# Start-up of the stencil constants on the PE and Vector engines, with reordered GpSimd work and a hoisted Vector ending

A Trainium2 kernel in raw Bass, reviewed for correctness before it was run.

## The reference

~~~python
import numpy as np
import jax
import jax.numpy as jnp
def _softmax(x, axis=-1):
    return jax.nn.softmax(x, axis=axis)
def _gelu(x):
    return jax.nn.gelu(x, approximate=True)
def _silu(x):
    return jax.nn.silu(x)
def _sigmoid(x):
    return jax.nn.sigmoid(x)
def _layernorm(x, axis=-1, eps=1e-05):
    m = jnp.mean(x, axis=axis, keepdims=True)
    v = jnp.var(x, axis=axis, keepdims=True)
    return (x - m) / jnp.sqrt(v + eps)
def _scatter_add(tgt, idx, src, axis=0):
    return tgt.at[idx].add(src)
def _segment_sum(src, seg, n):
    return jax.ops.segment_sum(src, seg, n)
kernel_name = 'mk_cond_resid_d2_seqx_r2_80887e'
def setup_inputs(seed: int=0):
    np.random.seed(seed)
    _w = jnp.asarray
    def _rec_inputs():
        import jax
        import jax.numpy as jnp
        _rk = jax.random.key(seed)
        x = 0.5 + 0.2887 * jax.random.normal(jax.random.fold_in(_rk, 1), (2, 2048, 512), jnp.float32)
        _lenS = 2048 - jax.random.randint(jax.random.fold_in(_rk, 7), (2,), 0, max(1, 2048 // 4) + 1, jnp.int32)
        _lenS2 = 2048 - jax.random.randint(jax.random.fold_in(_rk, 8), (2,), 0, max(1, 2048 // 4) + 1, jnp.int32)
        condB_zX = jax.random.uniform(jax.random.fold_in(_rk, 11), (2,), jnp.float32, 0.0, 0.983423)
        condB_zY = jax.random.uniform(jax.random.fold_in(_rk, 12), (2,), jnp.float32, 0.0, 0.979075)
        condB_zR = jax.random.uniform(jax.random.fold_in(_rk, 13), (2,), jnp.float32, 0.0, 0.9968)
        itok_B_0_2 = jax.random.randint(jax.random.fold_in(_rk, 14), (2,), 0, 3, jnp.int32)
        return (x, condB_zX, condB_zY, condB_zR, itok_B_0_2)
    x, condB_zX, condB_zY, condB_zR, itok_B_0_2 = _rec_inputs()
    def _L0_cond_setup():
        import jax, jax.numpy as jnp
        import numpy as np
        key = jax.random.key(seed)
        k1, k2, k3, k4 = jax.random.split(key, 4)
        B, H, W = (64, 512, 512)
        return {'y': jax.random.uniform(k1, (B, H, W), dtype=jnp.float32), 'zX': jax.random.uniform(k2, (B, 1), dtype=jnp.float32), 'zY': jax.random.uniform(k3, (B, 1), dtype=jnp.float32), 'zR': jax.random.uniform(k4, (B, 1), dtype=jnp.float32), 'dx': 1, 'dy': 1}
    _L0_cond_all = _L0_cond_setup()
    _L0_cond_in = {k: v for k, v in _L0_cond_all.items() if k in ()}
    del _L0_cond_all
    def _L1_cond_setup():
        import jax, jax.numpy as jnp
        import numpy as np
        NEG_INF = -1e+30
        key = jax.random.key(seed)
        k1, k2, k3, k4, k5 = jax.random.split(key, 5)
        B, S, D, A = (16, 512, 512, 128)
        hidden = jax.random.normal(k1, (B, S, D), dtype=jnp.float32)
        W1 = jax.random.normal(k2, (D, A), dtype=jnp.float32) / np.sqrt(D)
        b1 = jax.random.normal(k3, (A,), dtype=jnp.float32) * 0.01
        v = jax.random.normal(k4, (A,), dtype=jnp.float32) / np.sqrt(A)
        prompt_type_ids = jax.random.randint(k5, (B,), 0, 3, dtype=jnp.int32)
        return {'hidden': hidden, 'W1': W1, 'b1': b1, 'v': v, 'prompt_type_ids': prompt_type_ids}
    _L1_cond_all = _L1_cond_setup()
    _L1_cond_in = {k: v for k, v in _L1_cond_all.items() if k in ('W1', 'b1', 'v')}
    del _L1_cond_all
    return {'x': x, 'condB_zX': condB_zX, 'condB_zY': condB_zY, 'condB_zR': condB_zR, 'itok_B_0_2': itok_B_0_2, 'L1_cond_W1': _L1_cond_in['W1'], 'L1_cond_b1': _L1_cond_in['b1'], 'L1_cond_v': _L1_cond_in['v']}
def reference(x, condB_zX, condB_zY, condB_zR, itok_B_0_2, L1_cond_W1, L1_cond_b1, L1_cond_v):
    import jax
    import jax.numpy as jnp
    def _L0_cond_ref(y, zX, zY, zR, dx, dy):
        import jax, jax.numpy as jnp
        import numpy as np
        yp_x = jnp.pad(y, ((0, 0), (0, 0), (1, 1)), mode='reflect')
        lap_x = (yp_x[:, :, :-2] - 2.0 * y + yp_x[:, :, 2:]) / (dx * dx)
        yp_y = jnp.pad(y, ((0, 0), (1, 1), (0, 0)), mode='reflect')
        lap_y = (yp_y[:, :-2, :] - 2.0 * y + yp_y[:, 2:, :]) / (dy * dy)
        du_dt = zX[:, :, None] * lap_x + zY[:, :, None] * lap_y + zR[:, :, None] * y * (1.0 - y)
        return du_dt
    def _L1_cond_ref(hidden, W1, b1, v, prompt_type_ids):
        import jax, jax.numpy as jnp
        import numpy as np
        NEG_INF = -1e+30
        B, S, D = hidden.shape
        attn_in = jnp.tanh(jnp.einsum('bsd,da->bsa', hidden, W1) + b1)
        scores = jnp.einsum('bsa,a->bs', attn_in, v)
        idx = jnp.arange(S)
        j = idx[:, None]
        l = idx[None, :]
        prefix_m = l <= j
        postfix_m = l >= j
        cloze_m = l != j
        pt = prompt_type_ids[:, None, None]
        mask = jnp.where(pt == 0, prefix_m[None], jnp.where(pt == 1, postfix_m[None], cloze_m[None]))
        masked_scores = jnp.where(mask, scores[:, None, :], NEG_INF)
        p = jax.nn.softmax(masked_scores, axis=-1)
        cnt = jnp.sum(mask, axis=-1).astype(hidden.dtype)
        pooled = jnp.einsum('bjl,bld->bjd', p, hidden) / cnt[..., None]
        return pooled
    x = x + _L0_cond_ref(x, condB_zX[:, None], condB_zY[:, None], condB_zR[:, None], 1, 1)
    x = x + _L1_cond_ref(x, L1_cond_W1, L1_cond_b1, L1_cond_v, itok_B_0_2)
    return x
_drawn_inputs = setup_inputs
def setup_inputs(seed=0):
    import zlib
    import numpy as np
    out = dict(_drawn_inputs(seed))
    spreads = {}
    factors = {}
    for name, (base, spread) in spreads.items():
        noise = np.random.default_rng([zlib.crc32(name.encode()), seed]).standard_normal(out[name].shape)
        drawn = base * np.exp(spread * noise) if base else spread * noise
        out[name] = jnp.asarray(drawn.astype(out[name].dtype))
    for name, factor in factors.items():
        out[name] = (out[name] * factor).astype(out[name].dtype)
    return out
~~~

## The kernel before

This version passed the check below.

Parts that the change does not touch are left out, as marked.

~~~python
from contextlib import ExitStack
import concourse.bass as bass
from concourse import mybir
NB = 2
S = 2048
D = 512
A = 128
P = 128
DC = D // P
R = P - 2
KG = 8
GB = 4
FULL = 2 * KG
REST = S - FULL * R
HALF = P // 2
PAIRS = NB * KG + 1
LAST = NB * FULL
TILES = LAST + 1
BIG = 1.0e30
V_MAX = 20.0
CLAMP = 80.0
XS = 4
OS = 6
NS = 4
TYPES = 3
HALVES = (slice(0, D // 2), slice(D // 2, D))
ORDER = (0, 2, 1, 3)
FIRST = 1
ASIDE = (3,) + tuple(range(5, 17))
def build(nc, x, zX, zY, zR, itok, W1, b1, v, out):
    f32, i32 = mybir.dt.float32, mybir.dt.int32
    ALU, ACT = mybir.AluOpType, mybir.ActivationFunctionType
    ctx = ExitStack()
    with ctx:
        def sb(name, shape, dt=f32):
            return ctx.enter_context(nc.sbuf_tensor(name, shape, dt))
        def pb(name, shape):
            return ctx.enter_context(nc.psum_tensor(name, shape, f32))
        def sem(name):
            return ctx.enter_context(nc.semaphore(name))
        X1 = sb("X1", [P, TILES, D])
        xin = sb("xin", [P, XS, 2, D])
        XT = sb("XT", [P, S])[:, :]
# ... lines 44 to 48 left out
        hTz = sb("hTz", [A, P])
        M4 = sb("M4", [P, 2, GB, P])
        Mz = sb("Mz", [P, P])
        ident = sb("ident", [P, P])
        offd = sb("offd", [P, P])
        tri = sb("tri", [P, 3, P])
        maskT = sb("maskT", [P, 2, P])
        triC = sb("triC", [P, 2, P])
# ... lines 57 to 61 left out
        vb = sb("vb", [A, 2])
        zrow = sb("zrow", [1, 3, NB])
        vabs = sb("vabs", [A, 1])
        z = sb("z", [P, 3, 3])
        cdia = sb("cdia", [P, 3])
        nzR = sb("nzR", [P, 3])
        one = sb("one", [P, 1])
        spare = sb("spare", [P, 1])
# ... lines 70 to 84 left out
        fasti = sb("fasti", [P, 1], i32)
        srow = xin[:, 0:2, :, :].rearrange("p a b d -> p (a b d)")
        w0 = xin[:, 2:4, :, :].rearrange("p a b d -> p (a b d)")
        w1 = x1T[:, 0, :, :].rearrange("p c t -> p (c t)")
        w2 = x1T[:, 1, :, :].rearrange("p c t -> p (c t)")
        wgt = lr[:, 0:2, :, :].rearrange("p a b d -> p (a b d)")
        den = sq[:, 0:2, :, :].rearrange("p a b d -> p (a b d)")
        tb = lr[:, 2, :, :].rearrange("p a (k d) -> p (a k) d", d=P)
        tbm = sq[:, 2, 0, 0:P]
        ab = sb("ab", [P, 4, S])
        near = ab[:, 0:NS, :].rearrange("p s (q h d) -> p s q h d", q=2, h=2)
        mF = sb("mF", [P, R + FULL * R])
        mB = sb("mB", [P, S + 1])
        nat = outs[:, 0:4, :].rearrange("p (h a) (k d) -> p h (a k) d", h=2, d=P)
        natm = outs[:, 4, 0:P]
        xps = pb("xps", [P, 2, D])
        tps = pb("tps", [P, 2, D])
        U = pb("U", [P, 2, D])
        hps = pb("hps", [P, D])
        sps = pb("sps", [P, D])
        LC, LN = 64, 128
        unit = hTz[0:1, :]
        rows = M4[0:1, 1, 0:2, :]
        zall, col = sps[:, 256:262], tps[:, 0, 0:2]
        total, tall = sps[:, 264:265], sps[:, 265:267]
        s_x = [[sem(f"s_x_slot{k}_{h}") for h in range(2)] for k in range(XS)]
        s_small = sem("s_small")
        s_ti = sem("s_ti")
        s_w = sem("s_w")
        s_rows = sem("s_rows")
        s_zall = sem("s_zall")
        s_col = sem("s_col")
        s_vb = sem("s_vb")
        s_tf = sem("s_tf")
        s_tok = sem("s_tok")
        s_set = sem("s_set")
        s_z = sem("s_z")
        s_zlast = sem("s_zlast")
        s_cz2 = sem("s_cz2")
        s_one = sem("s_one")
        s_con = sem("s_con")
        s_pat = sem("s_pat")
        s_scl = sem("s_scl")
        s_nscl = sem("s_nscl")
        s_msk = sem("s_msk")
        s_pool = sem("s_pool")
        s_tri = sem("s_tri")
        s_vabs = sem("s_vabs")
        s_v1 = sem("s_v1")
        s_ty = sem("s_ty")
        s_bia = sem("s_bia")
        s_fast = sem("s_fast")
        s_sq = sem("s_sq")
        s_lr = sem("s_lr")
        s_A = sem("s_A")
# ... lines 140 to 180 left out
        def tiles_of(p):
            return (2 * p,) if p == PAIRS - 1 else (2 * p, 2 * p + 1)
        def kind(p):
            return 2 if p == PAIRS - 1 else p % 2
        def turned_as(i):
            return (i + FIRST) % 2 if i < 2 else i
# ... lines 187 to 211 left out
        def loads_of(p, h):
            if p == PAIRS - 1:
                return 4 if h == 0 else 0
            return 3 if p < NB and h == 0 else 1
        def loaded(p, h):
            return 16 * sum(loads_of(q, h) for q in range(p % XS, p + 1, XS))
        def near_loaded(p):
            return 16 * sum(6 if q == PAIRS - 1 else 4 for q in ASIDE if q <= p and (aside(q) - aside(p)) % NS == 0)
        def stored(q):
            return 16 * (len(range(q, TILES, OS)) + (1 if LAST % OS == q else 0))
        @block.sync
        def _(sp):
            def load(p):
                to = xin[:, p % XS, :, :]
                if p >= XS:
# ... lines 227 to 230 left out
                    else:
                        sp.wait_ge(s_sq, inside(q))
                        sp.wait_ge(s_A, inside(q))
                if p == PAIRS - 1:
                    for n in range(NB):
                        at = HALF * n
# ... lines 237 to 247 left out
            def load_near(p):
# ... lines 249 to 251 left out
                to, done = near[:, m % NS, :, :, :], s_near[m % NS]
                if p == PAIRS - 1:
                    for n in range(NB):
                        at = HALF * n
# ... lines 256 to 264 left out
            def store(j):
# ... lines 266 to 270 left out
                else:
                    n, r = place(i)
                    sp.dma_start(out[n, r:r + R, :], src[1:R + 1, :]).then_inc(s_store[j % OS], 16)
            sp.dma_start(zrow[:, 1, :], zY.rearrange("(o n) -> o n", o=1)).then_inc(s_small, 16)
            sp.dma_start(zrow[:, 2, :], zR.rearrange("(o n) -> o n", o=1)).then_inc(s_small, 16)
            load(0)
            load(1)
# ... lines 278 to 285 left out
            for k in range(KG):
                j = GB * (k - 1)
                for h in range(2):
                    p = 2 * k + 2 * XS - 1 + h
                    if p < PAIRS:
                        load(p)
                    if p in ASIDE:
# ... lines 293 to 304 left out
        def _(act):
            act.dma_start(zrow[:, 0, :], zX.rearrange("(o n) -> o n", o=1)).then_inc(s_small, 16)
            act.dma_start(rows[:, 0, :], v.rearrange("(o a) -> o a", o=1)).then_inc(s_rows, 16)
            act.dma_start(rows[:, 1, :], b1.rearrange("(o a) -> o a", o=1)).then_inc(s_rows, 16)
            act.dma_start(ti[:, :], itok.rearrange("(o n) -> o n", o=1)).then_inc(s_ti, 16)
            act.wait_ge(s_one, 1)
            nc.scalar.activation(spare[:, :], one[:, :], ACT.Exp)
            def squared_first():
# ... lines 313 to 322 left out
            def factor_of_x(p):
# ... lines 324 to 331 left out
                nc.scalar.activation(home(p)[:, 0:w, :], xin[:, p % XS, 0:w, :], ACT.Identity,
                                     bias=cdia[:, n:n + 1], scale=nzR[:, n:n + 1]).then_inc(s_u, 1)
            def keep_x1T(i):
                k = i // GB
# ... lines 336 to 362 left out
            def exp_last():
                act.wait_ge(s_s, KG + 1)
                nc.scalar.activation(e[:, LAST:TILES], sps[:, LAST:TILES], ACT.Exp,
                                     bias=bia[:, 1:2], scale=scl[:, 1:2]).then_inc(s_e, 1)
            def weights(k, which=range(GB)):
# ... lines 368 to 372 left out
                for m in which:
                    i = in_order(GB * k + m)
                    nc.scalar.activation(M4[:, k % 2, i - GB * k, :], maskT[:, 0, :], ACT.Copy, scale=e[:, i:i + 1]).then_inc(s_M, 1)
            def weights_last():
                act.wait_ge(s_e, KG + 1)
                nc.scalar.activation(Mz[:, :], maskT[:, 1, :], ACT.Copy, scale=e[:, LAST:TILES]).then_inc(s_M, 1)
            def counted(k):
# ... lines 380 to 382 left out
                for h in range(2):
                    i = GB * k + h
                    nc.scalar.activation(sps[:, LN + i:LN + i + 3:2], sps[:, LC + i:LC + i + 3:2], ACT.Copy,
                                         scale=cnt[:, 2 * k + h:2 * k + h + 1]).then_inc(s_lc, 1)
            def carry(j):
# ... lines 388 to 403 left out
            def halves():
                act.wait_ge(s_tri, 2)
                each = zall.rearrange("p (q n) -> p q n", n=NB)
                for n in range(NB):
                    half = slice(HALF * n, HALF * (n + 1))
                    nc.scalar.activation(z[half, :, 2:3], each[half, :, n:n + 1], ACT.Copy).then_inc(s_zlast, 1)
            def halves_taken():
                act.wait_ge(s_zlast, 2)
                to = cdia[:, 2:3]
                nc.scalar.activation(nzR[:, 2:3], z[:, 2, 2:3], ACT.Copy, scale=-1.0).then_inc(s_cz2, 1)
                nc.scalar.activation(to, z[:, 0, 2:3], ACT.Identity, bias=one[:, 0:1], scale=-2.0).then_inc(s_cz2, 1)
                act.wait_ge(s_cz2, 2)
# ... lines 416 to 438 left out
            for k in range(KG):
# ... lines 440 to 446 left out
                if k >= 1:
# ... lines 448 to 450 left out
                    carry(j + 1)
                if 2 * k + 4 in ASIDE and 2 * k + 4 < PAIRS - 1:
                    factor_of_x(2 * k + 4)
                if 2 * k + 6 < PAIRS and 2 * k + 6 not in ASIDE:
                    squared(2 * k + 6)
                exp(k)
# ... lines 457 to 466 left out
                elif k + 1 < KG:
                    if 2 * k + 4 == PAIRS - 1:
                        factor_of_x(PAIRS - 1)
                    carry(j + 2)
                    carry(j + 3)
                    counted(k)
                    if 2 * k + 5 < PAIRS:
                        factor_of_x(2 * k + 5)
                    weights(k)
# ... lines 476 to 508 left out
            with act.Else():
                act.nop()
        @block.gpsimd
        def _(pool):
            seq = [0]
            def link(ins):
                seq[0] += 1
                ins.then_inc(s_pool, 1)
                pool.wait_ge(s_pool, seq[0])
            def left_right_first():
                src, to = xin[:, 0, :, :], lr[:, 0, :, :]
                for h, s_done in ((FIRST, s_lr0), (1 - FIRST, s_lr)):
                    x_there(pool, 0, h)
                    pool.tensor_tensor(to[:, h, 0:D:D - 1], src[:, h, 1:D - 1:D - 3], src[:, h, 1:D - 1:D - 3], ALU.add)
                    pool.tensor_tensor(to[:, h, 1:D - 1], src[:, h, 0:D - 2], src[:, h, 2:D], ALU.add).then_inc(s_done, 1)
            def left_right(p):
                w = len(tiles_of(p))
                src, to = xin[:, p % XS, 0:w, :], lr[:, p % 3, 0:w, :]
                for h in range(w):
                    x_there(pool, p, h)
                if p >= 3:
                    pool.wait_ge(s_ev, p - 2)
                pool.tensor_tensor(to[:, :, 0:D:D - 1], src[:, :, 1:D - 1:D - 3], src[:, :, 1:D - 1:D - 3], ALU.add)
                pool.tensor_tensor(to[:, :, 1:D - 1], src[:, :, 0:D - 2], src[:, :, 2:D], ALU.add).then_inc(s_lr, 1)
            def above_below(p):
                m = aside(p)
                w = len(tiles_of(p))
                pool.wait_ge(s_near[m % NS], near_loaded(p))
                pool.wait_ge(s_ev, p - 2)
                pool.tensor_tensor(sq[:, p % 3, 0:w, :], near[:, m % NS, 0, 0:w, :], near[:, m % NS, 1, 0:w, :], ALU.add).then_inc(s_ud, 1)
            def local(p):
                left_right(p)
                if p in ASIDE:
                    above_below(p)
            pool.memset(one[:, :], 1.0).then_inc(s_one, 1)
            pool.memset(unit, 1.0).then_inc(s_one, 1)
            link(pool.memset(scl[:, 0:1], 1.0))
            link(pool.affine_select(out=scl[:, 0:1], in_=scl[:, 0:1], compare_op=ALU.is_ge, fill=0.0, base=R,
                                    pattern=[[0, 1]], channel_multiplier=-1))
            link(pool.memset(scl[0:1, 0:1], 0.0))
            link(pool.iota(cnti[:, 0:FULL], pattern=[[R, FULL]], base=0, channel_multiplier=1))
            link(pool.iota(cnti[:, FULL:FULL + 2], pattern=[[-HALF, 2]], base=FULL * R, channel_multiplier=1))
            pool.nop().then_inc(s_pat, 1)
            pool.wait_ge(s_set, 1)
            link(pool.affine_select(out=ident[:, :], in_=ident[:, :], compare_op=ALU.not_equal, fill=1.0, base=0,
                                    pattern=[[-1, P]], channel_multiplier=1))
            pool.wait_ge(s_set, 2)
            for side in (1, -1):
                link(pool.affine_select(out=offd[:, :], in_=offd[:, :], compare_op=ALU.not_equal, fill=1.0, base=side,
                                        pattern=[[-1, P]], channel_multiplier=1))
            pool.nop().then_inc(s_con, 1)
            pool.wait_ge(s_set, 3)
            for q in range(2):
                link(pool.affine_select(out=maskT[:, q, :], in_=maskT[:, q, :], compare_op=ALU.is_ge, fill=0.0, base=0,
                                        pattern=[[1, P]], channel_multiplier=-1))
            def masks():
                link(pool.memset(maskT[0:HALF, 1, HALF:P], 0.0))
                link(pool.tensor_copy(triC[:, :, :], maskT[:, :, :]))
                link(pool.memset(triC[0:1, :, 1:P], 0.0))
                link(pool.memset(triC[HALF:HALF + 1, 1, HALF + 1:P], 0.0))
                link(pool.tensor_copy(maskT[:, 0, 0:1], scl[:, 0:1]))
                link(pool.memset(maskT[0:1, 0, 0:1], 1.0))
                pool.nop().then_inc(s_msk, 1)
            def sums(k):
                for h in range(2):
                    pool.wait_ge(s_e, k + 1)
                    pool.wait_ge(s_cs, 2 * k + h + 1)
                    q = 2 * k + h
                    pool.tensor_tensor(cs[:, :, q + 1], cs[:, :, q], e[:, GB * k + h:GB * k + h + 3:2], ALU.add).then_inc(s_cs, 1)
            masks()
            left_right_first()
            for p in range(1, 5):
                local(p)
            for k in range(KG):
                if 2 * k + 5 < PAIRS:
                    local(2 * k + 5)
                sums(k)
                if 2 * k + 6 < PAIRS:
                    local(2 * k + 6)
        @block.vector
        def _(dve):
            vec = nc.vector
            def chain(s):
                seq = [0]
                def link(ins):
                    seq[0] += 1
                    ins.then_inc(s, 1)
                    dve.wait_ge(s, seq[0])
                return link
            link = chain(s_dve)
            glink = [chain(s) for s in s_dg]
            def settings():
                vec.memset(ident[:, :], 0.0).then_inc(s_set, 1)
                vec.memset(offd[:, :], 0.0).then_inc(s_set, 1)
                vec.memset(maskT[:, :, :], 1.0).then_inc(s_set, 1)
                link(vec.memset(scl[:, 1:2], 0.0))
                for n in range(NB):
                    link(vec.memset(scl[HALF * n:HALF * n + REST, 1:2], 1.0))
                    link(vec.memset(scl[HALF * n:HALF * n + 1, 1:2], 0.0))
                    link(vec.memset(scl[HALF * n + REST:HALF * n + REST + 1, 1:2], 1.0))
                link(vec.memset(onesC[:, :, :], 0.0))
                vec.memset(cs[:, :, 0:1], 0.0).then_inc(s_cs, 1)
                dve.wait_ge(s_pat, 1)
                vec.nop().then_inc(s_scl, 1)
                for q, (a, b) in enumerate(((1, P), (1, HALF), (HALF + 1, P))):
                    link(vec.tensor_copy(onesC[:, q, a:b], scl[:, 0:1].to_broadcast([P, b - a])))
                link(vec.tensor_copy(cnt[:, :], cnti[:, :]))
                link(vec.tensor_copy(cnt[HALF:P, FULL:FULL + 1], cnt[HALF:P, FULL + 1:FULL + 2]))
                vec.memset(cnt[0:1, :], 1.0).then_inc(s_msk, 1)
            def constants():
                dve.wait_ge(s_zall, 1)
                vec.tensor_copy(z[:, :, 0:2], zall.rearrange("p (q n) -> p q n", n=NB)).then_inc(s_z, 1)
                dve.wait_ge(s_z, 1)
                to = cdia[:, 0:2]
                link(vec.scalar_tensor_tensor(out=to, in0=zall[:, 0:2], scalar=-2.0, in1=z[:, 2, 0:2], op0=ALU.mult, op1=ALU.add))
                link(vec.scalar_tensor_tensor(out=to, in0=zall[:, 2:4], scalar=-2.0, in1=to, op0=ALU.mult, op1=ALU.add))
                dve.wait_ge(s_con, 1)
            def diagonals():
                to = cdia[:, 0:2]
                link(vec.tensor_scalar(to, zall[:, 4:6], 1.0, None, ALU.add))
                link(vec.scalar_tensor_tensor(out=to, in0=zall[:, 0:2], scalar=-2.0, in1=to, op0=ALU.mult, op1=ALU.add))
                link(vec.scalar_tensor_tensor(out=to, in0=zall[:, 2:4], scalar=-2.0, in1=to, op0=ALU.mult, op1=ALU.add))
            def tridiagonal(n):
                by = U[:, 0, n * P:(n + 1) * P]
                if n == 0:
                    link(vec.scalar_tensor_tensor(out=by, in0=ident[:, :], scalar=cdia[:, n:n + 1], in1=ident[:, :],
                                                  op0=ALU.mult, op1=ALU.add))
                else:
                    link(vec.tensor_scalar(by, ident[:, :], cdia[:, n:n + 1], None, ALU.mult))
                vec.scalar_tensor_tensor(out=tri[:, n, :], in0=offd[:, :], scalar=z[:, 1, n:n + 1], in1=by,
                                         op0=ALU.mult, op1=ALU.add).then_inc(s_tri, 1)
            def evict_first():
                for h, s_in, s_two, s_sum, s_part, s_done in ((FIRST, s_A0, s_sq0, s_lr0, s_sqd0, s_ev0),
                                                              (1 - FIRST, s_A, s_sq, s_lr, s_sqd, s_ev)):
                    dve.wait_ge(s_in, 1)
                    dve.wait_ge(s_two, 1)
                    vec.scalar_tensor_tensor(out=xps[:, h, :], in0=sq[:, 0, h, :], scalar=nzR[:, 0:1], in1=xps[:, h, :],
                                             op0=ALU.mult, op1=ALU.add).then_inc(s_part, 1)
                    dve.wait_ge(s_part, 1)
                    dve.wait_ge(s_sum, 1)
                    vec.scalar_tensor_tensor(out=X1[:, h, :], in0=lr[:, 0, h, :], scalar=z[:, 0, 0:1], in1=xps[:, h, :],
                                             op0=ALU.mult, op1=ALU.add).then_inc(s_done, 1)
            def evict(p):
                w, n, to = len(tiles_of(p)), kind(p), home(p)[:, 0:len(tiles_of(p)), :]
                if p in ASIDE:
                    m = aside(p)
                    dve.wait_ge(s_u, m)
                    if n == 2:
                        dve.wait_ge(s_cz2, 4)
                    vec.tensor_tensor(to, to, xin[:, p % XS, 0:w, :], ALU.mult).then_inc(s_ux, 1)
                    dve.wait_ge(s_ux, m)
                    dve.wait_ge(s_ud, m)
                    vec.scalar_tensor_tensor(out=to, in0=sq[:, p % 3, 0:w, :], scalar=z[:, 1, n:n + 1], in1=to,
                                             op0=ALU.mult, op1=ALU.add).then_inc(s_vert, 1)
                    dve.wait_ge(s_vert, m)
                else:
                    m = inside(p)
                    dve.wait_ge(s_A, m)
                    dve.wait_ge(s_sq, m)
                    vec.scalar_tensor_tensor(out=to, in0=sq[:, p % 3, 0:w, :], scalar=nzR[:, n:n + 1], in1=to,
                                             op0=ALU.mult, op1=ALU.add).then_inc(s_sqd, 1)
                    dve.wait_ge(s_sqd, m)
# ... lines 671 to 673 left out
            def decision():
                dve.wait_ge(s_v1, 1)
                dve.wait_ge(s_ty, 1)
                vec.tensor_copy(tf[:, :], tall).then_inc(s_tok, 1)
                link(vec.tensor_scalar(f[:, 0:1], tall[:, 0:1], 0.0, None, ALU.is_equal))
                link(vec.tensor_scalar(f[:, 1:2], tall[:, 1:2], 0.0, f[:, 0:1], ALU.is_equal, ALU.mult))
                vec.tensor_scalar(fasti[:, :], total, V_MAX, f[:, 1:2], ALU.is_le, ALU.mult).then_inc(s_fast, 1)
            def types():
                dve.wait_ge(s_tok, 1)
                link(vec.tensor_scalar(t[:, 0, :], tf[:, :], 0.0, None, ALU.is_equal))
                link(vec.tensor_scalar(t[:, 1, :], tf[:, :], 1.0, None, ALU.is_equal))
                link(vec.tensor_tensor(t[:, 2, :], t[:, 0, :], t[:, 1, :], ALU.add))
                link(vec.tensor_scalar(t[:, 2, :], t[:, 2, :], -1.0, 1.0, ALU.mult, ALU.add))
# ... lines 687 to 689 left out
                link(vec.tensor_tensor(cslope[:, :], t[:, 0, :], t[:, 1, :], ALU.subtract))
                link(vec.tensor_scalar(cbase[:, :], t[:, 1, :], float(S + 1), None, ALU.mult))
                link(vec.scalar_tensor_tensor(out=cbase[:, :], in0=t[:, 2, :], scalar=float(S - 1), in1=cbase[:, :],
                                              op0=ALU.mult, op1=ALU.add))
# ... lines 694 to 698 left out
            def factors(k):
                i = GB * k
                if k == KG - 1:
                    dve.wait_ge(s_L, KG)
                    count = cnt[:, 2 * k:2 * k + 2].rearrange("p (o h) -> p o h", o=1).to_broadcast([P, NB, 2])
                    vec.tensor_tensor(sps[:, LN + i:LN + i + GB].rearrange("p (n h) -> p n h", n=NB),
                                      sps[:, LC + i:LC + i + GB].rearrange("p (n h) -> p n h", n=NB), count, ALU.mult).then_inc(s_lc, 2)
                dve.wait_ge(s_lc, 2 * k + 2)
                vec.reciprocal(fac[:, i:i + GB], sps[:, LN + i:LN + i + GB]).then_inc(s_f, 1)
            def factors_last():
                dve.wait_ge(s_Lz, 1)
                vec.tensor_tensor(sps[:, LN + LAST:LN + TILES], sps[:, LC + LAST:LC + TILES], cnt[:, FULL:FULL + 1], ALU.mult).then_inc(s_lc, 1)
                dve.wait_ge(s_lc, 2 * KG + 1)
                vec.reciprocal(fac[:, LAST:TILES], sps[:, LN + LAST:LN + TILES]).then_inc(s_f, 1)
            def output(j):
                i = in_order(j)
# ... lines 715 to 721 left out
                    dve.wait_ge(s_cy, 2)
                vec.scalar_tensor_tensor(out=outs[:, j % OS, :], in0=bank(j), scalar=fac[:, i:i + 1], in1=X1[:, i, :],
                                         op0=ALU.mult, op1=ALU.add).then_inc(s_o, 1)
            def output_last():
                to = outs[:, LAST % OS, :]
                dve.wait_ge(s_f, KG + 1)
                dve.wait_ge(s_store[LAST % OS], 16 * (LAST // OS))
                for h, cols in enumerate(HALVES):
                    dve.wait_ge(s_Uy, h + 1)
                    vec.scalar_tensor_tensor(out=to[:, cols], in0=tps[:, h, 0:D // 2], scalar=fac[:, LAST:TILES], in1=X1[:, LAST, cols],
                                             op0=ALU.mult, op1=ALU.add).then_inc(s_o, 1)
            def middle(j):
                output(j)
                output(j + 1)
            def ending():
                middle(GB * (KG - 2))
                middle(GB * (KG - 2) + 2)
                factors(KG - 1)
                for j in range(GB * (KG - 1), LAST):
                    output(j)
                factors_last()
                output_last()
            settings()
            constants()
            tridiagonal(0)
            link(vec.tensor_scalar(nzR[:, 0:2], zall[:, 4:6], -1.0, None, ALU.mult))
            diagonals()
            tridiagonal(1)
            evict_first()
            for p in range(1, 4):
                evict(p)
            for k in range(KG - 1):
                j = GB * (k - 1)
                if k >= 1:
                    middle(j)
                if 2 * k + 4 < PAIRS - 1:
                    evict(2 * k + 4)
                if k >= 1:
                    middle(j + 2)
                else:
                    first_carries()
                if 2 * k + 5 < PAIRS - 1:
                    evict(2 * k + 5)
                else:
                    evict(PAIRS - 1)
                factors(k)
            def general(n):
                lk = glink[n]
                a_f, b_f, a_b, b_b = (ab[:, q, :] for q in range(4))
                def turned(to, full, rest):
                    for h in range(2):
                        lk(vec.transpose(tb[:, :, :], full(h)))
# ... lines 774 to 790 left out
                rest = wgt[:, KG * P:KG * P + P]
                lk(vec.tensor_copy(rest, sps[:, LAST:LAST + 1].to_broadcast([P, P])))
                turned(srow, score_columns, rest)
                lk(vec.memset(mF[:, 0:1], -BIG))
# ... lines 795 to 800 left out
                lk(vec.tensor_tensor(b_b, srow, mB[:, 0:S], ALU.subtract))
                vec.nop().then_inc(s_arg[n], 1)
                src = (mF[:, 0:S], mB[:, 1:S + 1], srow)
                lk(vec.tensor_scalar(den, src[0], pen[:, 0, n:n + 1], None, ALU.add))
                for q in (1, 2):
                    lk(vec.scalar_tensor_tensor(out=den, in0=src[q], scalar=pen[:, q, n:n + 1], in1=den, op0=ALU.add, op1=ALU.max))
                for q, w in enumerate((w0, w1, w2)):
                    lk(vec.tensor_tensor(w, src[q], den, ALU.subtract))
                    lk(vec.tensor_scalar(w, w, CLAMP, None, ALU.min))
                vec.nop().then_inc(s_arg[n], 1)
                dve.wait_ge(s_exp[n], 4)
                for q, w in enumerate((w0, w1, w2)):
                    lk(vec.tensor_scalar(w, w, allow[:, q, n:n + 1], None, ALU.mult))
                lk(vec.memset(mF[:, 0:1], 0.0))
                lk(vec.tensor_tensor_scan(mF[:, 1:S + 1], a_f, b_f, 0.0, ALU.mult, ALU.add))
# ... lines 816 to 820 left out
                lk(vec.tensor_tensor(den, den, w2, ALU.add))
                unit = one[:, 0:1].to_broadcast([P, S])
                lk(vec.tensor_tensor_scan(wgt, unit, unit, 0.0, ALU.mult, ALU.add))
                lk(vec.tensor_scalar(wgt, wgt, cslope[:, n:n + 1], cbase[:, n:n + 1], ALU.mult, ALU.add))
                lk(vec.tensor_tensor(den, den, wgt, ALU.mult))
# ... lines 826 to 831 left out
                for c in range(DC):
# ... lines 833 to 842 left out
                    lk(vec.tensor_tensor(XT[:, 1:S], w0[:, 1:S], wgt[:, 0:S - 1], ALU.mult))
                    lk(vec.tensor_tensor(res[:, 1:S], res[:, 1:S], XT[:, 1:S], ALU.add))
                    lk(vec.tensor_tensor(XT[:, 0:S - 1], w1[:, 0:S - 1], den[:, 1:S], ALU.mult))
                    lk(vec.tensor_tensor(res[:, 0:S - 1], res[:, 0:S - 1], XT[:, 0:S - 1], ALU.add))
                    if c >= 1:
                        dve.wait_ge(s_gst[n], 48 * c)
                    for h in range(2):
                        window = mF[:, R * h:R * h + FULL * R].rearrange("p (k r) -> p k r", r=2 * R)[:, :, 0:P]
                        lk(vec.transpose(tb[:, :, :], window))
                        for q in range(4):
                            for b in range(4):
                                lk(vec.tensor_copy(nat[32 * b:32 * b + 32, h, :, 32 * q:32 * q + 32],
                                                   tb[32 * q:32 * q + 32, :, 32 * b:32 * b + 32]))
                        lk(vec.tensor_tensor(nat[:, h, :, :], nat[:, h, :, :], tiles[:, :, 2 * n + h, cols], ALU.add))
                    lk(vec.transpose(tbm[:, 0:HALF], mF[:, FULL * R:FULL * R + HALF]))
                    for q in range(4):
                        for b in range(2):
                            at = HALF * n + 32 * b
                            lk(vec.tensor_copy(natm[at:at + 32, 32 * q:32 * q + 32], tbm[32 * q:32 * q + 32, 32 * b:32 * b + 32]))
                    half = slice(HALF * n, HALF * (n + 1))
                    lk(vec.tensor_tensor(natm[half, :], natm[half, :], X1[half, LAST, cols], ALU.add))
                    vec.nop().then_inc(s_nat[n], 1)
            decision()
            dve.wait_ge(s_fast, 1)
            short = dve.value_load(fasti[0:1, 0:1])
            with dve.If(short == 0):
                ending()
                types()
                for n in range(NB):
                    general(n)
            with dve.Else():
                ending()
        @block.tensor
        def _(pe):
            mm = nc.tensor.matmul
            def stencil_first():
                pe.wait_ge(s_tri, 1)
                for h, s_done in ((FIRST, s_A0), (1 - FIRST, s_A)):
                    x_there(pe, 0, h)
                    mm(xps[:, h, :], tri[:, 0, :], xin[:, 0, h, :], start=True, stop=True).then_inc(s_done, 1)
            def stencil(p):
                n = kind(p)
                pe.wait_ge(s_tri, max(n + 1, 2))
                if gone(p) >= 1:
                    pe.wait_ge(s_ev, gone(p))
                for h, i in enumerate(tiles_of(p)):
                    x_there(pe, p, h)
                    last = mm(home(p)[:, h, :], tri[:, n, :], xin[:, p % XS, h, :], start=True, stop=True)
                last.then_inc(s_A, 1)
            def turn(i):
                if i == FIRST:
                    pe.wait_ge(s_ev0, 1)
                else:
                    pe.wait_ge(s_ev, i // 2 + 1)
                if i >= 2:
# ... lines 898 to 900 left out
                for c in range(DC):
                    last = nc.tensor.transpose(tps[:, i % 2, c * P:(c + 1) * P], X1[:, i, c * P:(c + 1) * P], ident[:, :])
                last.then_inc(s_T, 1)
            def w1_product(k, part=slice(0, GB * P)):
# ... lines 905 to 909 left out
                for c in range(DC):
                    last = mm(hps[:, part], W1s[:, c, :], x1T[:, k % 2, c, part], start=(c == 0), stop=(c == DC - 1))
                last.then_inc(s_h, 1)
            def w1_last():
                pe.wait_ge(s_xT, TILES)
                pe.wait_ge(s_ev, PAIRS)
                for c in range(DC):
                    last = mm(xps[:, 0, 0:P], W1s[:, c, :], x1T[:, KG % 2, c, 0:P], start=(c == 0), stop=(c == DC - 1))
                last.then_inc(s_hz, 1)
            def scores(k):
                pe.wait_ge(s_hT, k + 1)
                for b in range(GB):
                    last = mm(hps[:, b:b + 1], hT[:, b * P:(b + 1) * P], vb[:, 0:1], start=True, stop=True)
                last.then_inc(s_s, 1)
            def scores_last():
                pe.wait_ge(s_hzT, 1)
                pe.wait_ge(s_f, KG - 1)
                pe.wait_ge(s_fast, 1)
                mm(sps[:, LAST:TILES], hTz[:, :], vb[:, 0:1], start=True, stop=True).then_inc(s_s, 1)
            def lengths(k):
                i = GB * k
                to = sps[:, LC + i:LC + i + GB]
                pe.wait_ge(s_e, KG + 1 if k == KG - 1 else k + 1)
                pe.wait_ge(s_cs, 2 * k + 2)
# ... lines 934 to 938 left out
                if k == TYPES:
                    pe.wait_ge(s_tf, 1)
                    mm(tall, unit, tfrow[:, :], start=True, stop=True).then_inc(s_ty, 1)
                mm(to, triC[:, 0, :], e[:, i:i + GB], start=True, stop=False)
                mm(to, onesC[:, 0, :], cs[:, :, 2 * k:2 * k + 2], start=False, stop=True).then_inc(s_L, 1)
            def lengths_last():
                to = sps[:, LC + LAST:LC + TILES]
                pe.wait_ge(s_cs, 2 * KG + 1)
                pe.wait_ge(s_f, KG)
                mm(to, triC[:, 1, :], e[:, LAST:TILES], start=True, stop=False)
                mm(to, onesC[:, 1, :], cs[:, 0, FULL:FULL + 1], start=False, stop=False)
                mm(to, onesC[:, 2, :], cs[:, 1, FULL:FULL + 1], start=False, stop=True).then_inc(s_Lz, 1)
            def pooled(j):
                i, k = in_order(j), j // GB
                pe.wait_ge(s_M, j + 1)
                if j >= 2:
                    pe.wait_ge(s_cz, j - 1)
                else:
                    pe.wait_ge(s_c, j + 1)
                if 2 <= j < LAST - 2:
                    pe.wait_ge(s_o, j - 1)
                mm(bank(j), M4[:, k % 2, i - GB * k, :], X1[:, i, :], start=True, stop=True).then_inc(s_U, 1)
            def pooled_last():
                pe.wait_ge(s_M, TILES)
                pe.wait_ge(s_cz, LAST - 1)
                for h, cols in enumerate(HALVES):
                    pe.wait_ge(s_cy, h + 1)
                    mm(tps[:, h, 0:D // 2], Mz[:, :], X1[:, LAST, cols], start=True, stop=True).then_inc(s_Uy, 1)
            def warm(*widths):
                for w in widths:
                    mm(hps[:, 0:w], one[:, 0:1].to_broadcast([P, P]), one[:, 0:1].to_broadcast([P, w]), start=True, stop=True)
            pe.wait_ge(s_one, 1)
            warm(512, 320)
            pe.wait_ge(s_one, 2)
            pe.wait_ge(s_small, 48)
            mm(zall, unit, zrow[:, :, :], start=True, stop=True).then_inc(s_zall, 1)
            warm(384)
            stencil_first()
            pe.wait_ge(s_rows, 32)
            mm(col[:, 0:1], rows[:, 0, :], one[0:1, 0:1], start=True, stop=True)
            mm(col[:, 1:2], rows[:, 1, :], one[0:1, 0:1], start=True, stop=True).then_inc(s_col, 1)
            stencil(1)
            for i in (FIRST, 1 - FIRST):
                turn(i)
            stencil(2)
            for i in (2, 3):
                turn(i)
            w1_product(0, slice(0, 2 * P))
            pe.wait_ge(s_zlast, 2)
            mm(total, one[:, 0:1].to_broadcast([A, P]), vabs[:, :], start=True, stop=True).then_inc(s_v1, 1)
            w1_product(0, slice(2 * P, GB * P))
            for k in range(KG):
                j = GB * (k - 1)
                if k >= 1:
                    w1_product(k)
                if k + 1 < KG:
                    for i in group(k + 1)[0:2]:
                        turn(i)
                else:
                    turn(LAST)
                if k >= 1:
# ... lines 1000 to 1002 left out
                    pooled(j + 1)
                if 2 * k + 4 < PAIRS - 1 and 2 * k + 4 not in ASIDE:
                    stencil(2 * k + 4)
                scores(k)
# ... lines 1007 to 1019 left out
_INS = ["x", "condB_zX", "condB_zY", "condB_zR", "itok_B_0_2", "L1_cond_W1", "L1_cond_b1", "L1_cond_v"]
def kernel(**inputs):
    import numpy as np
    import concourse.bacc as bacc
    from concourse.bass_utils import run_bass_kernel_spmd
    nc = bacc.Bacc("TRN2", target_bir_lowering=False, num_devices=1)
    arrays, args = {}, []
    for name in _INS:
        a = np.ascontiguousarray(inputs[name])
        arrays[f"in_{name}"] = a
        args.append(nc.dram_tensor(f"in_{name}", a.shape, mybir.dt.from_np(a.dtype), kind="ExternalInput").ap())
    out = nc.dram_tensor("out", (NB, S, D), mybir.dt.float32, kind="ExternalOutput").ap()
# ... lines 1032 to 1035 left out
~~~

## The change

The change shortens the path to the first stencil matmul. The diagonal term zR - 2 zX - 2 zY is accumulated by three one-row matmuls into a new PSUM view `dia`, and the Vector engine builds both tridiagonal matrices straight from `dia` and `zall` as per-partition scalars instead of through a chain of small ops. On GpSimd the first left/right sums run ahead of the mask set-up, and `sums(0)` runs ahead of `above_below(5)`. On the Vector engine `ending()` is issued before the branch on `fasti`, since both arms ran it anyway.

~~~diff
--- before.py
+++ after.py
@@ -104,16 +104,19 @@
         sps = pb("sps", [P, D])
         LC, LN = 64, 128
         unit = hTz[0:1, :]
         rows = M4[0:1, 1, 0:2, :]
+        minus = M4[0:1, 1, 2, :]
         zall, col = sps[:, 256:262], tps[:, 0, 0:2]
+        dia = sps[:, 268:270]
         total, tall = sps[:, 264:265], sps[:, 265:267]
         s_x = [[sem(f"s_x_slot{k}_{h}") for h in range(2)] for k in range(XS)]
         s_small = sem("s_small")
         s_ti = sem("s_ti")
         s_w = sem("s_w")
         s_rows = sem("s_rows")
         s_zall = sem("s_zall")
+        s_dia = sem("s_dia")
         s_col = sem("s_col")
         s_vb = sem("s_vb")
         s_tf = sem("s_tf")
         s_tok = sem("s_tok")
@@ -541,8 +544,9 @@
                 if p in ASIDE:
                     above_below(p)
             pool.memset(one[:, :], 1.0).then_inc(s_one, 1)
             pool.memset(unit, 1.0).then_inc(s_one, 1)
+            pool.memset(minus, -2.0).then_inc(s_one, 1)
             link(pool.memset(scl[:, 0:1], 1.0))
             link(pool.affine_select(out=scl[:, 0:1], in_=scl[:, 0:1], compare_op=ALU.is_ge, fill=0.0, base=R,
                                     pattern=[[0, 1]], channel_multiplier=-1))
             link(pool.memset(scl[0:1, 0:1], 0.0))
@@ -574,16 +578,21 @@
                     pool.wait_ge(s_e, k + 1)
                     pool.wait_ge(s_cs, 2 * k + h + 1)
                     q = 2 * k + h
                     pool.tensor_tensor(cs[:, :, q + 1], cs[:, :, q], e[:, GB * k + h:GB * k + h + 3:2], ALU.add).then_inc(s_cs, 1)
+            left_right_first()
             masks()
-            left_right_first()
             for p in range(1, 5):
                 local(p)
             for k in range(KG):
-                if 2 * k + 5 < PAIRS:
-                    local(2 * k + 5)
-                sums(k)
+                if k == 0:
+                    left_right(5)
+                    sums(0)
+                    above_below(5)
+                else:
+                    if 2 * k + 5 < PAIRS:
+                        local(2 * k + 5)
+                    sums(k)
                 if 2 * k + 6 < PAIRS:
                     local(2 * k + 6)
         @block.vector
         def _(dve):
@@ -614,30 +623,19 @@
                     link(vec.tensor_copy(onesC[:, q, a:b], scl[:, 0:1].to_broadcast([P, b - a])))
                 link(vec.tensor_copy(cnt[:, :], cnti[:, :]))
                 link(vec.tensor_copy(cnt[HALF:P, FULL:FULL + 1], cnt[HALF:P, FULL + 1:FULL + 2]))
                 vec.memset(cnt[0:1, :], 1.0).then_inc(s_msk, 1)
-            def constants():
-                dve.wait_ge(s_zall, 1)
-                vec.tensor_copy(z[:, :, 0:2], zall.rearrange("p (q n) -> p q n", n=NB)).then_inc(s_z, 1)
-                dve.wait_ge(s_z, 1)
-                to = cdia[:, 0:2]
-                link(vec.scalar_tensor_tensor(out=to, in0=zall[:, 0:2], scalar=-2.0, in1=z[:, 2, 0:2], op0=ALU.mult, op1=ALU.add))
-                link(vec.scalar_tensor_tensor(out=to, in0=zall[:, 2:4], scalar=-2.0, in1=to, op0=ALU.mult, op1=ALU.add))
-                dve.wait_ge(s_con, 1)
-            def diagonals():
-                to = cdia[:, 0:2]
-                link(vec.tensor_scalar(to, zall[:, 4:6], 1.0, None, ALU.add))
-                link(vec.scalar_tensor_tensor(out=to, in0=zall[:, 0:2], scalar=-2.0, in1=to, op0=ALU.mult, op1=ALU.add))
-                link(vec.scalar_tensor_tensor(out=to, in0=zall[:, 2:4], scalar=-2.0, in1=to, op0=ALU.mult, op1=ALU.add))
             def tridiagonal(n):
                 by = U[:, 0, n * P:(n + 1) * P]
-                if n == 0:
-                    link(vec.scalar_tensor_tensor(out=by, in0=ident[:, :], scalar=cdia[:, n:n + 1], in1=ident[:, :],
-                                                  op0=ALU.mult, op1=ALU.add))
-                else:
-                    link(vec.tensor_scalar(by, ident[:, :], cdia[:, n:n + 1], None, ALU.mult))
-                vec.scalar_tensor_tensor(out=tri[:, n, :], in0=offd[:, :], scalar=z[:, 1, n:n + 1], in1=by,
+                link(vec.scalar_tensor_tensor(out=by, in0=ident[:, :], scalar=dia[:, n:n + 1], in1=ident[:, :],
+                                              op0=ALU.mult, op1=ALU.add))
+                dve.wait_ge(s_zall, 1)
+                vec.scalar_tensor_tensor(out=tri[:, n, :], in0=offd[:, :], scalar=zall[:, NB + n:NB + n + 1], in1=by,
                                          op0=ALU.mult, op1=ALU.add).then_inc(s_tri, 1)
+            def constants():
+                link(vec.tensor_scalar(nzR[:, 0:2], zall[:, 4:6], -1.0, None, ALU.mult))
+                link(vec.tensor_scalar(cdia[:, 0:2], dia, 1.0, None, ALU.add))
+                vec.tensor_copy(z[:, :, 0:2], zall.rearrange("p (q n) -> p q n", n=NB)).then_inc(s_z, 1)
             def evict_first():
                 for h, s_in, s_two, s_sum, s_part, s_done in ((FIRST, s_A0, s_sq0, s_lr0, s_sqd0, s_ev0),
                                                               (1 - FIRST, s_A, s_sq, s_lr, s_sqd, s_ev)):
                     dve.wait_ge(s_in, 1)
@@ -741,13 +739,14 @@
                     output(j)
                 factors_last()
                 output_last()
             settings()
+            dve.wait_ge(s_con, 1)
+            dve.wait_ge(s_dia, 1)
+            tridiagonal(0)
             constants()
-            tridiagonal(0)
-            link(vec.tensor_scalar(nzR[:, 0:2], zall[:, 4:6], -1.0, None, ALU.mult))
-            diagonals()
             tridiagonal(1)
+            dve.wait_ge(s_z, 1)
             evict_first()
             for p in range(1, 4):
                 evict(p)
             for k in range(KG - 1):
@@ -862,17 +861,17 @@
                     half = slice(HALF * n, HALF * (n + 1))
                     lk(vec.tensor_tensor(natm[half, :], natm[half, :], X1[half, LAST, cols], ALU.add))
                     vec.nop().then_inc(s_nat[n], 1)
             decision()
+            ending()
             dve.wait_ge(s_fast, 1)
             short = dve.value_load(fasti[0:1, 0:1])
             with dve.If(short == 0):
-                ending()
                 types()
                 for n in range(NB):
                     general(n)
             with dve.Else():
-                ending()
+                dve.nop()
         @block.tensor
         def _(pe):
             mm = nc.tensor.matmul
             def stencil_first():
@@ -968,10 +967,13 @@
                 for w in widths:
                     mm(hps[:, 0:w], one[:, 0:1].to_broadcast([P, P]), one[:, 0:1].to_broadcast([P, w]), start=True, stop=True)
             pe.wait_ge(s_one, 1)
             warm(512, 320)
-            pe.wait_ge(s_one, 2)
+            pe.wait_ge(s_one, 3)
             pe.wait_ge(s_small, 48)
+            mm(dia, unit, zrow[:, 2, :], start=True, stop=False)
+            mm(dia, minus, zrow[:, 0, :], start=False, stop=False)
+            mm(dia, minus, zrow[:, 1, :], start=False, stop=True).then_inc(s_dia, 1)
             mm(zall, unit, zrow[:, :, :], start=True, stop=True).then_inc(s_zall, 1)
             warm(384)
             stencil_first()
             pe.wait_ge(s_rows, 32)
~~~

## The check

The check is the build for the chip, then a run in the instruction-level simulator with its race detector on. The run must end, and the outputs must be finite and agree with the reference within bounds. The ways it can end:

A. it passes
B. a data race: two accesses to the same memory (SBUF, PSUM or DRAM) that nothing orders, a PSUM bank conflict among them
C. a semaphore race: a wait that different increments can meet, or an increment or clear that is not ordered with a wait and can change what the wait sees
D. deadlock or hang: instructions wait on each other for ever, whether the build finds the cycle, the simulator stops, or the run times out
E. NaN or inf turns up in an output or on the way
F. wrong values: finite, but they differ from the reference by more than the check allows
G. a read of memory that was never written or still holds another tile's data, or an access out of bounds
H. the build refuses the kernel: no space, an operand or instruction that the hardware rules do not allow, or a check of the builder such as low-precision accumulation
I. the chip stops the program with an error

## The review, before the run

**PSUM bank of `sps` (least trusted).** `sps` is `[P, D]` fp32, which is 512 × 4 = 2048 bytes, exactly one bank. `zall` (256:262), `total`, `tall` (264:267) and the new `dia` (268:270) all lie in it, with disjoint columns.

The PE now issues `mm(dia, minus, zrow[:, 1, :], start=False, stop=True).then_inc(s_dia, 1)`. It follows at once with `mm(zall, unit, zrow[:, :, :], start=True, stop=True).then_inc(s_zall, 1)`, with no wait between them.

The Vector engine does `dve.wait_ge(s_con, 1)`, `dve.wait_ge(s_dia, 1)`, then the first op of `tridiagonal(0)` with `scalar=dia[:, n:n + 1]`. Only after that op does it reach `dve.wait_ge(s_zall, 1)`. `s_con` comes from GpSimd, which has not waited on the PE, so it adds no order.

The Vector read of `dia` and the PE write of `zall` are therefore unordered on one bank, over all 128 partitions. Disjoint columns do not help: the Trainium skill's PSUM page gives bank × quadrant as the unit of collision, whatever the address.

The rest of the kernel keeps this bank exclusive:
- `halves` waits `s_tri` 2 before ACT reads `zall`.
- `mm(total, ...)` waits `s_zlast` 2.
- `scores_last` waits `s_f` and `s_fast` although it writes other columns.

The old code waited `s_zall` before any Vector read. Waiting on `s_zall` before `tridiagonal(0)` would close the hole, as would putting `dia` in another idle bank.

**Later `sps` accesses.** `constants()` and `tridiagonal(1)` run after `s_zall`. All Vector reads precede the second `s_tri` increment in program order, and ACT waits for that. Safe.

**Accumulation.** `dia` opens with `start=True`, adds twice, and closes before `zall` clears the bank's bits. Data stay; only bits go. Safe.

**Algebra.** `dia` = zR - 2zX - 2zY. `by` = ident·dia + ident for both n, and `cdia` = dia + 1, matching the former `diagonals()`. `zrow` rows 0, 1, 2 are zX, zY, zR.

**`minus`.** It is `M4[0:1, 1, 2, :]`, disjoint from `rows` (indices 0:2). GpSimd writes it, and the PE waits `s_one` 3 before reading. All three increments come from GpSimd in order, so the waits for 1 and 3 have one meaning each. ACT first overwrites M4 half 1 in `weights(1)`, long after PE work that follows these matmuls.

**Operands.** A PSUM pointer scalar is new here. The second op of `tridiagonal` has one PSUM tensor input (`by`) plus that scalar, and the PSUM page does not count pointer scalars against the limit of one. A small build risk remains.

**`z`, `nzR`, `cdia`.** The last two are linked; `z` is covered by `dve.wait_ge(s_z, 1)` before `evict_first()`. `nzR` and `cdia` still complete before `s_tri` 2.

**GpSimd order.** `left_right_first` waits only for x loads, so moving it ahead of `masks()` delays `s_msk` and cannot block it. `sums(0)` needs `s_e` 1, hence `scores(0)`, whose PE prefix needs pairs up to 2 evicted. Pair 3 uses `above_below(3)`, which is already done. Nothing before `exp(0)` needs `above_below(5)`. The near slots hold pairs 3, 5, 6, 7; pair 8 reuses pair 3's slot, so loads do not close a cycle either.

**Vector ending.** `decision()` still precedes `ending()`, so `s_fast` is raised before the PE needs it in `scores_last`. `ending()` uses no `link` counter and leaves `fasti` alone. Each path runs it once, as before.

**Chances.** A 24, B 65, C 2, D 3, E 0.5, F 1.5, G 1, H 2.5, I 0.5.

Forecast: B

## The result

The version failed with a data race.

~~~text
PsumBankConflict: PSUM bank conflict (core 0): DVE READ(sps) and the earlier PE WRITE(sps) both use PSUM bank 7, partitions 0-31, and nothing orders them: the earlier instruction is PE instruction #6 and engine DVE is only synchronized with PE instructions through #5. Two engines may not access one 2048-byte PSUM bank within the same 32-partition quadrant at the same time, reads included and whether or not their bytes overlap (here partitions 0-127 on PE and 0-127 on DVE): the bank is one single-ported RAM per partition and the hardware does not arbitrate. On trn2 the NEFF runs to completion and NRT reports TRAINIUM_NC_ERROR_TYPE_PSUM_COLLISION (NRT_EXEC_COMPLETED_WITH_ERR, code 1004), a colliding read can return corrupted data and a colliding Activation or DVE write is mostly dropped; measured for every pairing of a PE write, an Activation read or write and a DVE read or write in one block, clean across quadrants and across banks. Order the two with a semaphore wait, or put them on different banks. (neuron-cc's scheduler fences such pairs, in a pass concourse does not run; Tile serializes the accesses to each PSUM bank.)
Prior Instruction I-3359 :  PE Matmult out=[dt.float32@sps_set+256:[[512, 128], [1, 6]]] in=[dt.float32@zrow_set:[[6, 1], [1, 6]], dt.float32@hTz_set:[[128, 1], [1, 128]]] start_tensor_calc=True stop_tensor_calc=True tile_size=(32, 128) tile_position=(0, 0)  update:S[s_zall]++1
Current Instruction I-1019 : DVE TensorScalarPtr wait:S[s_dia]>=1 out=[dt.float32@U_set:[[1024, 128], [1, 128]]] in=[dt.float32@ident_set:[[128, 128], [1, 128]], dt.float32@sps_set+268:[[512, 128], [1, 1]], dt.float32@ident_set:[[128, 128], [1, 128]]] op0=AluOpType.mult reverse0=False op1=AluOpType.add reverse1=False apply_transpose=False is_tensor_scalar_addr=False is_scalar_tensor_tensor=True is_tensor_tensor_scan=False negate_second_output=False  update:S[s_dve]++1
~~~

## The repair

A later version passed the same check. Against the failing version:

~~~diff
--- before.py
+++ after.py
@@ -109,19 +109,18 @@
         zall, col = sps[:, 256:262], tps[:, 0, 0:2]
         dia = sps[:, 268:270]
         total, tall = sps[:, 264:265], sps[:, 265:267]
         s_x = [[sem(f"s_x_slot{k}_{h}") for h in range(2)] for k in range(XS)]
         s_small = sem("s_small")
         s_ti = sem("s_ti")
         s_w = sem("s_w")
         s_rows = sem("s_rows")
         s_zall = sem("s_zall")
-        s_dia = sem("s_dia")
         s_col = sem("s_col")
         s_vb = sem("s_vb")
         s_tf = sem("s_tf")
         s_tok = sem("s_tok")
         s_set = sem("s_set")
         s_z = sem("s_z")
         s_zlast = sem("s_zlast")
         s_cz2 = sem("s_cz2")
         s_one = sem("s_one")
@@ -622,19 +621,18 @@
                 for q, (a, b) in enumerate(((1, P), (1, HALF), (HALF + 1, P))):
                     link(vec.tensor_copy(onesC[:, q, a:b], scl[:, 0:1].to_broadcast([P, b - a])))
                 link(vec.tensor_copy(cnt[:, :], cnti[:, :]))
                 link(vec.tensor_copy(cnt[HALF:P, FULL:FULL + 1], cnt[HALF:P, FULL + 1:FULL + 2]))
                 vec.memset(cnt[0:1, :], 1.0).then_inc(s_msk, 1)
             def tridiagonal(n):
                 by = U[:, 0, n * P:(n + 1) * P]
                 link(vec.scalar_tensor_tensor(out=by, in0=ident[:, :], scalar=dia[:, n:n + 1], in1=ident[:, :],
                                               op0=ALU.mult, op1=ALU.add))
-                dve.wait_ge(s_zall, 1)
                 vec.scalar_tensor_tensor(out=tri[:, n, :], in0=offd[:, :], scalar=zall[:, NB + n:NB + n + 1], in1=by,
                                          op0=ALU.mult, op1=ALU.add).then_inc(s_tri, 1)
             def constants():
                 link(vec.tensor_scalar(nzR[:, 0:2], zall[:, 4:6], -1.0, None, ALU.mult))
                 link(vec.tensor_scalar(cdia[:, 0:2], dia, 1.0, None, ALU.add))
                 vec.tensor_copy(z[:, :, 0:2], zall.rearrange("p (q n) -> p q n", n=NB)).then_inc(s_z, 1)
             def evict_first():
                 for h, s_in, s_two, s_sum, s_part, s_done in ((FIRST, s_A0, s_sq0, s_lr0, s_sqd0, s_ev0),
                                                               (1 - FIRST, s_A, s_sq, s_lr, s_sqd, s_ev)):
@@ -735,19 +733,19 @@
                 middle(GB * (KG - 2))
                 middle(GB * (KG - 2) + 2)
                 factors(KG - 1)
                 for j in range(GB * (KG - 1), LAST):
                     output(j)
                 factors_last()
                 output_last()
             settings()
             dve.wait_ge(s_con, 1)
-            dve.wait_ge(s_dia, 1)
+            dve.wait_ge(s_zall, 1)
             tridiagonal(0)
             constants()
             tridiagonal(1)
             dve.wait_ge(s_z, 1)
             evict_first()
             for p in range(1, 4):
                 evict(p)
             for k in range(KG - 1):
                 j = GB * (k - 1)
@@ -966,19 +964,19 @@
             def warm(*widths):
                 for w in widths:
                     mm(hps[:, 0:w], one[:, 0:1].to_broadcast([P, P]), one[:, 0:1].to_broadcast([P, w]), start=True, stop=True)
             pe.wait_ge(s_one, 1)
             warm(512, 320)
             pe.wait_ge(s_one, 3)
             pe.wait_ge(s_small, 48)
             mm(dia, unit, zrow[:, 2, :], start=True, stop=False)
             mm(dia, minus, zrow[:, 0, :], start=False, stop=False)
-            mm(dia, minus, zrow[:, 1, :], start=False, stop=True).then_inc(s_dia, 1)
+            mm(dia, minus, zrow[:, 1, :], start=False, stop=True)
             mm(zall, unit, zrow[:, :, :], start=True, stop=True).then_inc(s_zall, 1)
             warm(384)
             stencil_first()
             pe.wait_ge(s_rows, 32)
             mm(col[:, 0:1], rows[:, 0, :], one[0:1, 0:1], start=True, stop=True)
             mm(col[:, 1:2], rows[:, 1, :], one[0:1, 0:1], start=True, stop=True).then_inc(s_col, 1)
             stencil(1)
             for i in (FIRST, 1 - FIRST):
                 turn(i)
~~~

## Which parts matter

Each of these was run through the same check:

- only the part of the repair at lines 631 to 631 (from `dve.wait_ge(s_zall, 1)`) of the failing version: failed with a data race, as before
- only the part of the repair at lines 744 to 744 (from `dve.wait_ge(s_dia, 1)`) of the failing version: passed the check
- only the part of the repair at lines 975 to 975 (from `mm(dia, minus, zrow[:, 1, :], start=False, stop=True).then_inc(s_dia, `) of the failing version: deadlocked ("DeadlockException: Deadlock detected! / simulate(): machine quiescent with 13 timeline(s) still parked — deadlock: /   core 0 I-1019: parked on SemWait { wait: SyncWait { sync_type: semaphore, id: 113, ant_name: Some("s_dia"), wait_mode: sem_ge_imm, wait_value: Some(1), wait_reg: None }, receive_overhead_ns: 7 }")

## Why

**The fault.** `dia = sps[:, 268:270]` and `zall`, `sps[:, 256:262]`, lie in one PSUM bank, since `sps` is `[P, D]` fp32, or 2048 bytes per partition. The tool calls it bank 7.

On the PE, the last `dia` matmul carries `.then_inc(s_dia, 1)`. The next instruction is `mm(zall, unit, zrow[:, :, :], start=True, stop=True).then_inc(s_zall, 1)`, with no wait between them. On the Vector engine the code waits for `s_con`, then runs `dve.wait_ge(s_dia, 1)` and enters `tridiagonal(0)`. Its first op reads `dia[:, n:n + 1]`. Only its second op is preceded by `dve.wait_ge(s_zall, 1)`.

**How the message arises.** Count the PE's matmuls: `warm(512, 320)` gives #1 and #2, the three `dia` matmuls are #3 to #5, and `zall` is #6. `s_dia` is raised by #5, so a Vector op that has waited for it is synchronised through #5 only. This is exactly what the tool prints.

I-1019 is the first op of `tridiagonal(0)`: it reads `sps_set+268` and writes the start of `U`, which is `by` for n = 0. I-3359 writes six columns from `sps_set+256`, which is `zall`. The columns are disjoint, but the bank and the partitions are the same, and nothing orders the two. `s_con` does not help, because GpSimd raises it without any wait on the PE.

The version before was safe here: its `constants()` ran first and opened with `dve.wait_ge(s_zall, 1)`, so no Vector read of the bank came ahead of the `zall` matmul (#3 there, without the `dia` matmuls).

**What cures it.** The replacement of `dve.wait_ge(s_dia, 1)` by `dve.wait_ge(s_zall, 1)` before `tridiagonal(0)` passes by itself. The wait now covers #6, and with it #3 to #5, since matmuls complete in program order. `dia` is therefore complete as well. The next PE write to `sps` is `mm(total, ...)`, which waits for `s_zlast` 2. ACT raises that only after `s_tri` 2, which follows the early Vector reads. This is a real order, so it cures the fault and does not merely silence the check.

**What does not.** Removing the inner `dve.wait_ge(s_zall, 1)` alone still races, because the first op is untouched. Once the outer wait is on `s_zall`, the inner one is redundant: the run with only the outer change kept it and passed, and the full repair drops it and passed.

Removing `.then_inc(s_dia, 1)` alone deadlocks. The waiter, I-1019, still waits for `s_dia` at 1, and the only increment in the PE's code is gone. It is tidying that becomes safe once the wait on `s_dia` has gone, and so is dropping the declaration.

**Not settled.** Moving `dia` to a bank idle at that moment should also work (not run). No run shows how much time the earlier start on `dia` alone would have saved.

## On a chip

It can do harm on a chip: the Trainium skill's PSUM page reports that a TensorE write meeting a VectorE read in one bank and quadrant raises `PSUM_COLLISION` (status 1004) and gives the reader wrong data in much of a whole-bank read (less for smaller footprints), disjoint columns included. A spoiled `dia` would go into `by` and so into `tri[:, 0, :]`. Whether the short `zall` matmul and this read would actually overlap in time is not shown by anything here.

## The review in hindsight

The review was right on letter, place and cure. The deciding step was to find the size of `sps`, "512 × 4 = 2048 bytes, exactly one bank", and then to ask what the PE does after it raises `s_dia`. That showed the `zall` matmul running beside "the first op of `tridiagonal(0)`", the same pair as I-3359 and I-1019. It also ruled out `s_con` as a source of order, which the tool's "only synchronized with PE instructions through #5" bears out.

Its first remedy, a wait on `s_zall` before `tridiagonal(0)`, is the part of the repair that passes by itself. Its second, another idle bank, was not run.

The places it cleared are left as they were by the repair, which passed: the `minus` row, the accumulation into `dia`, the GpSimd reorder and the hoisted `ending()`. The build risk it left open for a PSUM pointer scalar is answered by the same pass. No real flaw stands out.

## What to carry to other kernels

When a change adds an earlier semaphore so that a reader can start on part of a PSUM bank, look at what the writing engine issues next: if it writes the same bank on the same partitions, that write and the read have to be ordered too, by a wait on one side or the other, even when the columns differ. Group small PSUM results by bank and let the consumer wait on the last matmul of the group, which covers the earlier ones because matmuls complete in order; then check that the next write to that bank waits for the consumer's reads. When the wait on a semaphore is replaced, change the wait first: removing only the increment left the old waiter parked for ever.
